# ReLU, projected 8-bit quantisation, and covariance-based channel attention

A Trainium2 kernel in raw Bass, and a series of changes to it. Each change is traced through the code, then its result is given.

The kernel works in three blocks on explicit semaphores. The first applies ReLU, projects each sample on the tensor engine and records per-channel extremes in `pmax` and `pmin`; it stores `NL` samples to `p0_dram` and keeps `RES` = 4 samples in `p_res`. In the second, VectorE quantises tiles of `pt` into `qt` and of `p_res` into `q_res`, ScalarE copies the codes in place while adding them into `qsum`, and the sync engine reloads `pt` and stores codes to `q_dram`. The third block reads the codes into `q8`, converts them to fp16 in `qr`, and forms covariance, attention and the scaled output. Within the second block `p_loaded`, `quantised`, `summed`, `q_stored`, `res_quantised` and `res_stored` pass each buffer from one engine to the next.

## The inputs

The reference program's inputs, by name, type and shape:

~~~text
x: float32 [32, 256, 56, 56]
L0_conv_u: float32 [256, 256]
L0_conv_clampVal: float32 [256]
L1_conv_w_conv1: float32 [256, 256]
L1_conv_g1: float32 [256]
L1_conv_b1: float32 [256]
L1_conv_w_dr: float32 [128, 256]
L1_conv_b_dr: float32 [128]
L1_conv_g_dr: float32 [128]
L1_conv_be_dr: float32 [128]
L1_conv_g_row: float32 [128]
L1_conv_be_row: float32 [128]
L1_conv_w_row: float32 [128, 4, 128]
L1_conv_b_row: float32 [512]
L1_conv_w_fc: float32 [256, 512]
L1_conv_b_fc: float32 [256]
~~~

## The kernel

This version passes the check below. Parts that the changes do not touch are left out, as marked.

~~~python
from contextlib import ExitStack
import concourse.bass as bass
from concourse import mybir
from concourse.alu_op_type import AluOpType as ALU
ACT = mybir.ActivationFunctionType
F32 = mybir.dt.float32
F32R = mybir.dt.float32r
F16 = mybir.dt.float16
U8 = mybir.dt.uint8
AX_X = mybir.AxisListType.X
AX_XY = mybir.AxisListType.XY
P = 128
BANK = 512
BN = 1.0 / (1.0 + 1e-5) ** 0.5
LEVELS = 255.0
HALF = 128.0
TOP = 2.0 ** 15
LIFT = 2.0 ** 14
TINY = 1e-20
def wait_from(eng, semaphore, value):
    if not (isinstance(value, int) and value <= 0):
        eng.wait_ge(semaphore, value)
def layer_kernel(nc, x, u, clamp, w1, g1, b1, wdr, b_dr, g_dr, be_dr, g_row, be_row,
                 w_row, b_row, w_fc, b_fc, out):
    N, C, HH, WW = x.shape
    M = HH * WW
    K = C // P
    J = w_row.shape[1]
    RES = 4
    NL = N - RES
    assert C == 2 * P and wdr.shape[0] == P and NL % 2 == 0 and NL // 2 >= 2 * RES + 3
    x_v = x.rearrange("n (k p) h w -> n p k (h w)", p=P)
    out_v = out.rearrange("n (k p) h w -> n p k (h w)", p=P)
    p0_dram = nc.dram_tensor("p0_scratch", [N, K, P, M], F32, kind="Internal").ap()
    p0_v = p0_dram.rearrange("n k p m -> n p k m")
    q_dram = nc.dram_tensor("q_scratch", [N, P, K, M], U8, kind="Internal").ap()
    with ExitStack() as ctx:
        def sb(name, shape, dt=F32, stack=ctx):
            return stack.enter_context(nc.sbuf_tensor(name, shape, dt))
        def ps(name, shape, stack):
            return stack.enter_context(nc.psum_tensor(name, shape, F32))
        def sem(name):
            return ctx.enter_context(nc.semaphore(name))
        u_sb = sb("u_sb", [P, K, C])
        w1_sb = sb("w1_sb", [P, K, C])
        wdr_sb = sb("wdr_sb", [P, C])
        wrow_sb = sb("wrow_sb", [P, J, P])
        wfc_sb = sb("wfc_sb", [P, K, J * P])
        cv = sb("cv", [P, K])
        ncv = sb("ncv", [P, K])
        g1_sb = sb("g1_sb", [P, K])
# ... lines 52 to 66 left out
        G = BANK // P
# ... lines 68 to 93 left out
        SUBS = 4
        S = M // SUBS
        SC = S // 2
# ... lines 97 to 101 left out
        PER = NL // RES
# ... lines 103 to 110 left out
        with ExitStack() as a:
# ... lines 112 to 122 left out
            def p_psum(k, m):
                return pp[:, k % 2, m, :, 0:SC]
            @block.sync
            def _(sp):
# ... lines 127 to 142 left out
                def load(n, turn, k):
                    sp.wait_ge(split_done, SUBS * (turn - 1) + k + 1)
                    sp.dma_start(xs[:, k], x_v[n, :, :, k * S:(k + 1) * S]).then_inc(x_loaded[k], 16)
                def store(n, k):
                    sp.wait_ge(p_ready, SUBS * n + k + 1)
                    sp.dma_start(p0_v[n, :, :, k * S:(k + 1) * S], po[k]).then_inc(p_stored[k], 16)
                def load_and_store(n_load, n_store, turn, first=False):
                    for k in range(SUBS):
                        load(n_load, turn, k)
                        if k > 0:
                            store(n_store, k - 1)
                        elif not first:
                            store(n_store - 1, SUBS - 1)
                def group(r, more):
                    load_and_store(PER * r + 1, PER * r, (PER + 1) * r + 1, first=True)
                    with sp.Fori(1, PER - 1) as s:
                        load_and_store(PER * r + s + 1, PER * r + s, (PER + 1) * r + s + 1)
                    load_and_store(NL + r, PER * r + PER - 1, (PER + 1) * r + PER)
                    if more:
                        load(PER * r + PER, (PER + 1) * r + PER + 1, 0)
                    store(PER * r + PER - 1, SUBS - 1)
                    if more:
                        for k in range(1, SUBS):
                            load(PER * r + PER, (PER + 1) * r + PER + 1, k)
# ... lines 167 to 170 left out
            def _(act):
                def sample(i):
                    for k in range(SUBS):
                        g = SUBS * i + k
                        act.wait_ge(x_loaded[k], 16 * (i + 1))
                        for m in range(K):
                            last = nc.scalar.activation(xs[:, k, m], xs[:, k, m], ACT.Relu,
                                                        accum_out=xsum[:, m, bass.ds(g, 1)])
                        last.then_inc(relu_done, 1)
                        wait_from(act, mm_done, K * (g - 1))
                        act.wait_ge(relu_done, g + 1)
                        nc.scalar.activation(xh[:, k % 2], xs[:, k], ACT.Copy).then_inc(high_done, 1)
                sample(0)
                with act.Fori(1, N) as i:
                    sample(i)
                for k in range(SUBS):
                    act.wait_ge(p_stored[k], 16 * NL + 16)
                act.wait_ge(params_loaded, 16 * (5 + 4 * K + 5))
                nc.scalar.activation(g1_sb[:], g1_sb[:], ACT.Copy, scale=BN)
                nc.scalar.activation(grow_sb[:], grow_sb[:], ACT.Copy, scale=BN / M)
                nc.scalar.activation(ncv[:], cv[:], ACT.Copy, scale=-1.0)
                for j in range(J):
                    nc.scalar.activation(wfc_t[:, j, 0, :], wrow_sb[:, j, :], ACT.Copy, scale=berow_sb[:, 0:1],
                                         accum_out=rconst[:, j:j + 1])
                nc.scalar.activation(gdr_sb[:], gdr_sb[:], ACT.Copy, scale=BN).then_inc(act_step, 1)
                act.wait_ge(act_step, 1)
                for k in range(K):
# ... lines 198 to 205 left out
            def _(pool):
# ... lines 207 to 211 left out
                def sample(i):
                    for k in range(SUBS):
                        g = SUBS * i + k
                        pool.wait_ge(high_done, g + 1)
                        wait_from(pool, mm_done, K * (g - 1))
                        nc.gpsimd.tensor_tensor(xl[:, k % 2], xs[:, k], xh[:, k % 2].bitcast(F32),
                                                ALU.subtract).then_inc(split_done, 1)
                sample(0)
                with pool.Fori(1, N) as i:
# ... lines 221 to 227 left out
                        def multiply(m, parts, first, final):
                            for n, (lhs, rhs) in enumerate(parts):
                                for c in range(2):
                                    last = nc.tensor.matmul(
                                        pp[:, k % 2, m, c, 0:SC], lhs, rhs[:, c * SC:(c + 1) * SC],
                                        start=first and n == 0, stop=final and n == len(parts) - 1)
                            return last
# ... lines 235 to 247 left out
            def _(dve):
                dve.wait_ge(u_loaded, 16)
                nc.vector.tensor_copy(uh[:], u_sb[:]).then_inc(u_split, 1)
                dve.wait_ge(u_split, 1)
                nc.vector.tensor_tensor(ul[:], u_sb[:], uh[:].bitcast(F32), ALU.subtract).then_inc(u_split, 1)
                def evacuate(g, k, target, last):
                    for m in range(K):
                        dve.wait_ge(mm_done, K * g + m + 1)
                        copy = nc.vector.tensor_scalar(target(m), p_psum(k, m), 0.0, None, ALU.add, ALU.max,
                                                       accum_out=pmax[:, m, bass.ds(g, 1)])
                        if m == K - 1 and last is not None:
                            copy.then_inc(last, 1)
                        nc.vector.tensor_reduce(pmin[:, m, bass.ds(g, 1)], p_psum(k, m), AX_XY,
                                                ALU.min).then_inc(psum_read, 1)
                def stored_sample(n, turn):
                    for k in range(SUBS):
                        dve.wait_ge(p_stored[k], 16 * n + 16)
                        evacuate(SUBS * turn + k, k,
                                 lambda m: po[k][:, m].rearrange("p (c s) -> p c s", c=2), p_ready)
                def resident_sample(r, turn):
                    for k in range(SUBS):
                        evacuate(SUBS * turn + k, k,
                                 lambda m: p_res[:, bass.ds(r, 1), m, k * S:(k + 1) * S].rearrange(
                                     "p o (c s) -> p (o c) s", c=2), None)
                for k in range(SUBS):
                    dve.sem_inc(p_stored[k], 16)
# ... lines 274 to 276 left out
                    resident_sample(r, (PER + 1) * r + PER)
        TILES = 2 * K
        PAIRS = NL // 2
        p_loaded = [sem(f"p_loaded{t}") for t in range(TILES)]
        q_stored = [sem(f"q_stored{s}") for s in range(2)]
        mean_done, shift_done = sem("mean_done"), sem("shift_done")
        res_quantised, res_summed = sem("res_quantised"), sem("res_summed")
        res_stored = [sem(f"res_stored{k}") for k in range(K)]
        quantised, summed = sem("quantised"), sem("summed")
        turned, turned_read = sem("turned"), sem("turned_read")
        scaled_w, scaled_v, abs_done = sem("scaled_w"), sem("scaled_v"), sem("abs_done")
        sums_done, parts_made, weights_done = sem("sums_done"), sem("parts_made"), sem("weights_done")
        rows_made, rows_spread = sem("rows_made"), sem("rows_spread")
        with ExitStack() as b:
            pt = sb("pt", [P, TILES, M], stack=b)
            qt = sb("qt", [P, 2, K, M], U8, stack=b)
            q_res = sb("q_res", [P, K, M], U8, stack=b)
            qa = sb("qa", [P, K], stack=b)
            lo = sb("lo", [P, K], stack=b)
            hi = sb("hi", [P, K], stack=b)
            same = sb("same", [P, K], stack=b)
            ud32, w32, v32 = u_t, w1u_t, wdrg_t
            absw, absv = w1_sb, wdr_sb[:].rearrange("p (k o) -> p k o", k=K)
            absu = u_sb
            diags = wfc_sb[:, 0, 0:3 * P].rearrange("p (n c) -> p n c", n=3)
            row_diags = wfc_sb[:, 1].rearrange("p (n c) -> p n c", n=2 * K)
            scaled_u = u_sb
            shift_ps = ps("shift_ps", [P, BANK], b)
            spread_ps = ps("spread_ps", [P, BANK], b)
            shift, sum_w, plain_bh, sum_v, sum_u = (shift_ps[:, n * K:(n + 1) * K] for n in range(5))
            u_ps = ps("u_ps", [P, K, C], b)
            w1_ps = ps("w1_ps", [P, K, C], b)
            w1u_ps = ps("w1u_ps", [P, K, C], b)
            wdr_ps = ps("wdr_ps", [P, BANK], b)
            wfc_ps = ps("wfc_ps", [P, J, K, P], b)
            rows_ps = u_ps
            block = b.enter_context(nc.Block())
            @block.sync
            def _(sp):
                for k in range(SUBS):
                    sp.wait_ge(p_stored[k], 16 * NL + 16)
                for t in range(TILES):
                    sp.dma_start(pt[:, t], p0_dram[t // K, t % K]).then_inc(p_loaded[t], 16)
                def pair(n, more=True, resident=None):
                    for t in range(TILES):
                        if t % K == K - 1:
                            sp.wait_ge(summed, K * n + t + 1)
                        elif more:
                            sp.wait_ge(quantised, K * n + t + 1)
                        if more:
                            sp.dma_start(pt[:, t], p0_dram[n + 2 + t // K, t % K]).then_inc(p_loaded[t], 16)
                        if t % K == K - 1:
                            sp.dma_start(q_dram[n + t // K], qt[:, t // K]).then_inc(q_stored[t // K], 16)
                            if resident is not None and t == K - 1:
                                i, h = resident
                                sp.dma_start(q_dram[i + NL, :, h], q_res[:, h]).then_inc(res_stored[h], 16)
                pair(0)
                with sp.Fori(0, RES) as i:
                    for h in range(2):
                        pair(4 * i + 2 * h + 2, resident=(i, h))
                with sp.Fori(4 * RES + 2, NL - 2, 2) as n:
                    pair(n)
                pair(NL - 2, more=False)
                for s in range(2):
                    sp.wait_ge(q_stored[s], 16 * PAIRS)
                    sp.wait_ge(res_stored[s], 16 * RES)
            @block.tensor
            def _(pe):
                pe.wait_ge(scaled, 1)
                for k in range(K):
                    for m in range(K):
# ... lines 348 to 373 left out
                for m in range(K):
                    for weights, column, out_sums in ((absw, ones[:, 0:1], sum_w), (w1g_t, None, plain_bh),
                                                      (absu, ones[:, 0:1], sum_u)):
                        for k in range(K):
                            last = nc.tensor.matmul(out_sums[:, m:m + 1], weights[:, k, m * P:(m + 1) * P],
                                                    mn[:, k:k + 1] if column is None else column,
                                                    start=k == 0, stop=k == K - 1)
                last.then_inc(sums_done, 1)
# ... lines 382 to 388 left out
                                            stop=k == K - 1)
                last.then_inc(sums_done, 1)
                pe.wait_ge(parts_made, 1)
                nc.tensor.matmul(spread_ps[:, 0:3 * P], ones[:], diags.rearrange("p n c -> p (n c)"),
                                 start=True, stop=True).then_inc(sums_done, 1)
            @block.scalar
            def _(act):
                act.wait_ge(turned, 1)
                nc.scalar.activation(w1g_t[:], w1_ps[:], ACT.Copy).then_inc(turned_read, 1)
                nc.scalar.activation(u_t[:], u_ps[:], ACT.Copy)
                nc.scalar.activation(wdrg_t[:], wdr_ps[:, 0:K * P].rearrange("p (k o) -> p k o", k=K), ACT.Copy)
                act.wait_ge(turned, 2)
                nc.scalar.activation(wfc_t[:], wfc_ps[:], ACT.Copy)
                def resident_tile(i, h):
                    act.wait_ge(res_quantised, K * i + h + 1)
                    nc.scalar.activation(q_res[:, h], q_res[:, h], ACT.Copy,
                                         accum_out=qsum[:, h, bass.ds(i + NL, 1)]).then_inc(res_summed, 1)
                def two_samples(p):
                    for t in range(TILES):
                        act.wait_ge(quantised, TILES * p + t + 1)
                        nc.scalar.activation(qt[:, t // K, t % K], qt[:, t // K, t % K], ACT.Copy,
                                             accum_out=qsum[:, t % K, bass.ds(2 * p + t // K, 1)]
                                             ).then_inc(summed, 1)
                def round_of_pairs(i):
                    for h in range(2):
                        resident_tile(i, h)
                        two_samples(2 * i + h + 1)
                two_samples(0)
                act.wait_ge(turned, 3)
                nc.scalar.activation(w1u_t[:], w1u_ps[:], ACT.Copy).then_inc(turned_read, 1)
                resident_tile(0, 0)
                two_samples(1)
                act.wait_ge(scaled_w, 1)
                nc.scalar.activation(absu[:], ud32[:], ACT.Abs)
                nc.scalar.activation(absw[:], w32[:], ACT.Abs).then_inc(abs_done, 1)
                resident_tile(0, 1)
# ... lines 425 to 432 left out
            def _(dve):
                steps = [0]
                def settle(ins):
                    steps[0] += 1
                    ins.then_inc(vec_step, 1)
                    dve.wait_ge(vec_step, steps[0])
                dve.wait_ge(relu_done, SUBS * N)
                settle(nc.vector.tensor_reduce(mn[:], xsum[:], AX_X, ALU.add))
                nc.vector.tensor_scalar(mn[:], mn[:], 1.0 / (N * M), None, ALU.mult).then_inc(mean_done, 1)
                nc.vector.tensor_reduce(hi[:], pmax[:], AX_X, ALU.max)
                settle(nc.vector.tensor_reduce(lo[:], pmin[:], AX_X, ALU.min))
                dve.wait_ge(shift_done, 1)
                nc.vector.tensor_tensor(hi[:], hi[:], shift, ALU.subtract)
                settle(nc.vector.tensor_tensor(lo[:], lo[:], shift, ALU.subtract))
                dve.wait_ge(scaled, 1)
                for ext in (hi, lo):
                    settle(nc.vector.tensor_tensor(ext[:], ext[:], ncv[:], ALU.max))
                    settle(nc.vector.tensor_tensor(ext[:], ext[:], cv[:], ALU.min))
                settle(nc.vector.tensor_tensor(hi[:], hi[:], lo[:], ALU.subtract))
                settle(nc.vector.tensor_scalar(same[:], hi[:], 0.0, None, ALU.is_equal))
                nc.vector.tensor_scalar(inv[:], hi[:], 1.0 / LEVELS, None, ALU.mult)
                settle(nc.vector.tensor_tensor(hi[:], hi[:], same[:], ALU.add))
                settle(nc.vector.reciprocal(hi[:], hi[:]))
                nc.vector.tensor_tensor(lo[:], lo[:], shift, ALU.add)
                settle(nc.vector.tensor_scalar(qa[:], hi[:], LEVELS, None, ALU.mult))
                def two_samples(i):
                    for t in range(TILES):
                        dve.wait_ge(p_loaded[t], 16 * (i + 1))
                        if t % K == 0:
                            wait_from(dve, q_stored[t // K], 16 * i)
                        nc.vector.tensor_scalar(qt[:, t // K, t % K], pt[:, t], lo[:, t % K:t % K + 1],
                                                qa[:, t % K:t % K + 1], ALU.subtract, ALU.mult).then_inc(quantised, 1)
                def resident_tile(i, h):
                    wait_from(dve, res_stored[h], 16 * i)
                    nc.vector.tensor_scalar(q_res[:, h:h + 1], p_res[:, bass.ds(i, 1), h], lo[:, h:h + 1],
                                            qa[:, h:h + 1], ALU.subtract, ALU.mult).then_inc(res_quantised, 1)
                def round_of_pairs(i):
                    for h in range(2):
                        resident_tile(i, h)
                        two_samples(2 * i + h + 1)
                two_samples(0)
                dve.wait_ge(turned_read, 2)
                for k in range(K):
                    nc.vector.tensor_scalar(ud32[:, k], u_t[:, k], inv[:, k:k + 1], None, ALU.mult)
                    last = nc.vector.tensor_scalar(w32[:, k], w1u_t[:, k], inv[:, k:k + 1], None, ALU.mult)
                last.then_inc(scaled_w, 1)
                resident_tile(0, 0)
                two_samples(1)
                dve.wait_ge(sums_done, 1)
                settle(nc.vector.tensor_tensor(bh, b1_sb[:], plain_bh, ALU.add))
                settle(nc.vector.tensor_scalar(abs_bh, bh, -1.0, None, ALU.mult))
                settle(nc.vector.tensor_tensor(abs_bh, abs_bh, bh, ALU.max))
                settle(nc.vector.scalar_tensor_tensor(out=s_inv[:], in0=sum_w, scalar=LEVELS, in1=abs_bh,
                                                      op0=ALU.mult, op1=ALU.add))
                settle(nc.vector.tensor_scalar(s_inv[:], s_inv[:], TINY, 1.0 / TOP, ALU.max, ALU.mult))
                nc.vector.reciprocal(s_h[:], s_inv[:])
                settle(nc.vector.tensor_scalar(scale_cy[:, :, 0], sum_u, TINY, 1.0 / HALF, ALU.max, ALU.mult))
                settle(nc.vector.reciprocal(s_y[:], scale_cy[:, :, 0]))
                for n, v in enumerate((s_h, s_y)):
                    for m in range(K):
                        last = nc.vector.tensor_scalar(row_diags[:, K * n + m], ident[:], v[:, m:m + 1], None,
                                                       ALU.mult)
                last.then_inc(rows_made, 1)
                for k in range(K):
                    last = nc.vector.tensor_scalar(v32[:, k], wdrg_t[:, k], s_inv[:, k:k + 1], None, ALU.mult)
                last.then_inc(scaled_v, 1)
                settle(nc.vector.tensor_scalar(abs_bd[:, 0:1], bd[:], -1.0, None, ALU.mult))
                nc.vector.tensor_tensor(abs_bd[:, 0:1], abs_bd[:, 0:1], bd[:], ALU.max)
                resident_tile(0, 1)
                two_samples(2)
                dve.wait_ge(rows_spread, 1)
                for k in range(K):
                    nc.vector.tensor_tensor(w32[:, k], w32[:, k], rows_ps[:, 0], ALU.mult)
                    last = nc.vector.tensor_tensor(scaled_u[:, k], ud32[:, k], rows_ps[:, 1], ALU.mult)
                settle(last)
                nc.vector.tensor_copy(wh[:], w32[:])
                settle(nc.vector.tensor_copy(udh[:], scaled_u[:]))
                nc.vector.tensor_tensor(wl[:], w32[:], wh[:], ALU.subtract)
                nc.vector.tensor_tensor(udl[:], scaled_u[:], udh[:], ALU.subtract)
# ... lines 512 to 522 left out
                for k in range(K):
                    last = nc.vector.scalar_tensor_tensor(out=v32[:, k], in0=v32[:, k], scalar=LIFT,
                                                          in1=spread_ps[:, 0:P], op0=ALU.mult, op1=ALU.mult)
                settle(last)
                settle(nc.vector.tensor_copy(vh[:], v32[:]))
                nc.vector.tensor_tensor(vl[:], v32[:], vh[:], ALU.subtract)
                for t in range(G):
                    nc.vector.tensor_copy(nb[:, t], spread_ps[:, P:2 * P])
# ... lines 531 to 541 left out
        CH = -(-M // BANK)
# ... lines 543 to 546 left out
        LEAD = 2
        Y_LAG = 4
        assert LEAD + Y_LAG < CH
        q_loaded = [sem(f"q_loaded{a}") for a in range(2)]
        out_stored = [sem(f"out_stored{a}") for a in range(2)]
        mean_q, constant_done, bias_done = sem("mean_q"), sem("constant_done"), sem("bias_done")
        q_converted, z_done, z_read = sem("q_converted"), sem("z_done"), sem("z_read")
        hh_done, h_split, d_done, d_read = sem("hh_done"), sem("h_split"), sem("d_done"), sem("d_read")
        gh_done, g_split, cov_done, cov_read = sem("gh_done"), sem("g_split"), sem("cov_done"), sem("cov_read")
        hl_copied, diag_done, spread_done = sem("hl_copied"), sem("diag_done"), sem("spread_done")
        cov_centred, r_summed, r_done = sem("cov_centred"), sem("r_summed"), sem("r_done")
        weighted_done = sem("weighted_done")
        logits_done, att_done, attb_done = sem("logits_done"), sem("att_done"), sem("attb_done")
        y_done, y_free = sem("y_done"), sem("y_free")
        with ExitStack() as c_:
            def cb(name, shape, dt=F32):
                return sb(name, shape, dt, stack=c_)
            q8 = cb("q8", [P, 2, K, M], U8)
            qr = cb("qr", [P, 2, K, M], F16)
            h32 = cb("h32", [P, 2, K, BANK])
            hh = cb("hh", [P, 2, K, BANK], F16)
            hl = cb("hl", [P, 2, K, BANK], F16)
            g32 = cb("g32", [P, G, P])
            gg = cb("gg", [P, 2, G, 2 * P + 2], F16)
            yo = cb("yo", [P, 2, K, M])
            sb_h = cb("sb_h", [P, K])
            hl_sb = cb("hl_sb", [P, P])
            a_sb = cb("a_sb", [P, P])
            s_sb = cb("s_sb", [P, 1])
            dg = cb("dg", [P, P])
            cov_sb = cb("cov_sb", [P, P])
            prod = cb("prod", [P, J, P])
            r0 = cb("r0", [P, J])
            r = cb("r", [P, J])
            weighted = cb("weighted", [P, K, P])
            att = cb("att", [P, K])
            att_cy = cb("att_cy", [P, K, 2])
            cy = scale_cy[:, :, 1]
            z_ps = ps("z_ps", [P, K, BANK], c_)
# ... lines 586 to 590 left out
            def phases(eng, phase):
                phase(0, 0)
                phase(0, 1)
                with eng.Fori(1, N // 2 - 1) as i:
                    phase(i, 0)
                    phase(i, 1)
                phase(N // 2 - 1, 0)
                phase(N // 2 - 1, 1)
                phase(N // 2, 0)
                phase(N // 2, 1)
            def exists(r2, a, back=0, ahead=0):
                first, final = (r2, r2) if isinstance(r2, int) else (1, N // 2 - 2)
                n = 2 * first + a - back + ahead
                n_last = 2 * final + a - back + ahead
                assert (n >= 0) == (n_last >= 0) and (n < N) == (n_last < N)
                return 0 <= n < N
            def first_chunk(r2, a):
                return 2 * CH * r2 + CH * a
            def has(r2, a, s, lag):
                return exists(r2, a, back=-((s - lag) // CH))
            def columns(c):
                return slice(starts[c], starts[c] + widths[c])
            def output_chunk(r2, a, s):
                return first_chunk(r2, a) - CH + s - Y_LAG, 1 - a if s >= Y_LAG else a, (s - Y_LAG) % CH
            @block.sync
            def _(sp):
                def load(n, r2, a):
                    sp.dma_start(q8[:, a], q_dram[n]).then_inc(q_loaded[a], 16)
                load(0, 0, 0)
                load(1, 0, 1)
                def store(n, a, first, end):
                    part = slice(starts[first], starts[end - 1] + widths[end - 1])
                    sp.wait_ge(y_free, K + K * (CH * n + end))
                    sp.dma_start(out_v[n, :, :, part], yo[:, a, :, part]).then_inc(out_stored[a], 16)
                def phase(r2, a):
                    if exists(r2, a, back=1) and exists(r2, a, ahead=1):
                        sp.wait_ge(q_converted, first_chunk(r2, a))
                        load(2 * r2 + a + 1, r2 + a, 1 - a)
                    if exists(r2, a, back=2) and exists(r2, a, back=1):
                        store(2 * r2 + a - 2, a, 0, CH)
# ... lines 631 to 637 left out
            def _(pe):
                pe.wait_ge(mean_q, 1)
                for m in range(K):
                    for k in range(K):
# ... lines 642 to 651 left out
                def phase(r2, a):
                    for s in range(CH):
                        g = first_chunk(r2, a) + s
                        if exists(r2, a):
                            w = widths[s]
                            pe.wait_ge(q_converted, g + 1)
                            for m in range(K):
                                wait_from(pe, z_read, K * (g - 1) + m + 1)
# ... lines 660 to 719 left out
            def _(act):
# ... lines 721 to 724 left out
                def phase(r2, a):
                    for s in range(CH):
                        g = first_chunk(r2, a) + s
                        if exists(r2, a):
# ... lines 729 to 736 left out
                            nc.scalar.activation(hh[:, par, :, 0:w], h32[:, par, :, 0:w],
                                                 ACT.Copy).then_inc(hh_done, 1)
                        n = 2 * r2 + a
                        if s == Y_LAG and exists(r2, a, back=1):
                            act.wait_ge(logits_done, n)
                            act.wait_ge(y_free, K + K * (first_chunk(r2, a) - CH))
# ... lines 743 to 747 left out
                            for m in range(K):
                                last = nc.scalar.activation(att_cy[:, m], scale_cy[:, m], ACT.Copy,
                                                            scale=att[:, m:m + 1])
                            last.then_inc(attb_done, 1)
                            act.wait_ge(attb_done, n)
                            act.wait_ge(out_stored[1 - a], 16 * (r2 + a))
                        if has(r2, a, s, CH + Y_LAG):
                            o, slot, c = output_chunk(r2, a, s)
                            for m in range(K):
                                act.wait_ge(y_done, K * o + m + 1)
                                nc.scalar.activation(yo[:, slot, m, columns(c)], y_ps[:, m, 0:widths[c]],
                                                     ACT.Identity, scale=att_cy[:, m, 0:1],
                                                     bias=att_cy[:, m, 1:2]).then_inc(y_free, 1)
                phases(act, phase)
            @block.vector
            def _(dve):
                steps = [0]
                def settle(ins):
                    steps[0] += 1
                    ins.then_inc(prepare_step, 1)
                    dve.wait_ge(prepare_step, steps[0])
                dve.wait_ge(summed, TILES * PAIRS)
                dve.wait_ge(res_summed, K * RES)
                def convert(a, c):
                    nc.vector.tensor_scalar(qr[:, a, :, columns(c)], q8[:, a, :, columns(c)], HALF, None,
                                            ALU.subtract).then_inc(q_converted, 1)
                settle(nc.vector.tensor_reduce(mq, qsum[:], AX_X, ALU.add))
                nc.vector.tensor_scalar(mq, mq, 1.0 / (N * M), HALF, ALU.mult, ALU.subtract).then_inc(mean_q, 1)
                nc.vector.memset(gg[:], 1.0)
                dve.wait_ge(constant_done, 1)
                nc.vector.tensor_tensor(cy, mn[:], ch_ps[:, 0:K], ALU.subtract).then_inc(constant_done, 1)
                dve.wait_ge(q_loaded[0], 16)
                for c in range(LEAD):
                    convert(0, c)
                dve.wait_ge(constant_done, 3)
                settle(nc.vector.tensor_tensor(bh, b1_sb[:], cov_ps[:, 0:K], ALU.add))
                nc.vector.tensor_tensor(sb_h[:], s_h[:], bh, ALU.mult).then_inc(bias_done, 1)
                def phase(r2, a):
                    n = 2 * r2 + a
                    for s in range(CH):
                        g = first_chunk(r2, a) + s
                        par = (CH * a + s) % 2
                        if s == 1 and exists(r2, a, back=1):
                            dve.wait_ge(cov_done, first_chunk(r2, a))
                            nc.vector.tensor_copy(hl_sb[:], cov_ps[:, P:2 * P]).then_inc(hl_copied, 1)
# ... lines 793 to 795 left out
                            dve.wait_ge(hl_copied, n)
                            nc.vector.tensor_tensor(a_sb[:], cov_ps[:, 0:P], hl_sb[:], ALU.add).then_inc(cov_read, 1)
                        if has(r2, a, s, 1):
                            dw = widths[(s - 1) % CH]
                            dt, dq = -(-dw // P), min(P, dw)
                            dve.wait_ge(d_done, g)
                            nc.vector.scalar_tensor_tensor(out=g32[0:dq, 0:dt], in0=d_ps[0:dq, 1 - par, 0:dt],
                                                           scalar=1.0 / LIFT, in1=nb[0:dq, 0:dt], op0=ALU.mult,
                                                           op1=ALU.max).then_inc(d_read, 1)
                            dve.wait_ge(d_read, g)
                            wait_from(dve, cov_done, g - 2)
                            nc.vector.tensor_copy(gg[0:dq, 1 - par, 0:dt, 0:P], g32[0:dq, 0:dt]).then_inc(gh_done, 1)
                            dve.wait_ge(gh_done, g)
                            nc.vector.tensor_tensor(gg[0:dq, 1 - par, 0:dt, P:2 * P], g32[0:dq, 0:dt],
                                                    gg[0:dq, 1 - par, 0:dt, 0:P], ALU.subtract).then_inc(g_split, 1)
                        if exists(r2, a):
                            w = widths[s]
                            dve.wait_ge(hh_done, g + 1)
                            nc.vector.tensor_tensor(hl[:, par, :, 0:w], h32[:, par, :, 0:w], hh[:, par, :, 0:w],
                                                    ALU.subtract).then_inc(h_split, 1)
                        if s == 2 and exists(r2, a, back=1):
                            dve.wait_ge(spread_done, n)
                            dve.wait_ge(cov_read, n)
                            nc.vector.scalar_tensor_tensor(out=a_sb[:], in0=ch_ps[:, P:2 * P], scalar=s_sb[:, 0:1],
                                                           in1=a_sb[:], op0=ALU.mult,
                                                           op1=ALU.add).then_inc(cov_centred, 1)
                            dve.wait_ge(cov_centred, 2 * n - 1)
                            nc.vector.tensor_tensor(cov_sb[:], ch_ps[:, 0:P], a_sb[:],
                                                    ALU.add).then_inc(cov_centred, 1)
                            dve.wait_ge(cov_centred, 2 * n)
                            for j in range(J):
# ... lines 827 to 830 left out
                            dve.wait_ge(r_summed, n)
                            nc.vector.tensor_tensor(r[:], r0[:], rconst[:], ALU.add).then_inc(r_done, 1)
                        if s == 3 and exists(r2, a, back=1):
                            dve.wait_ge(r_done, n)
# ... lines 835 to 837 left out
                            for j in range(1, J):
                                dve.wait_ge(weighted_done, J * (n - 1) + j)
                                nc.vector.scalar_tensor_tensor(
                                    out=weighted[:], in0=wfc_t[:, j], scalar=r[:, j:j + 1], in1=weighted[:],
                                    op0=ALU.mult, op1=ALU.add).then_inc(weighted_done, 1)
                        if has(r2, a, s, -LEAD):
                            c = (s + LEAD) % CH
# ... lines 845 to 850 left out
_INS = ["x", "L0_conv_u", "L0_conv_clampVal", "L1_conv_w_conv1", "L1_conv_g1", "L1_conv_b1", "L1_conv_w_dr",
        "L1_conv_b_dr", "L1_conv_g_dr", "L1_conv_be_dr", "L1_conv_g_row", "L1_conv_be_row", "L1_conv_w_row",
        "L1_conv_b_row", "L1_conv_w_fc", "L1_conv_b_fc"]
def kernel(**inputs):
# ... lines 855 to 860 left out
    for name in _INS:
        a = _np.ascontiguousarray(inputs[name])
        arrays[f"in_{name}_dram"] = a
        args.append(nc.dram_tensor(f"in_{name}_dram", a.shape, _mybir.dt.from_np(a.dtype), kind="ExternalInput").ap())
    shape = inputs["x"].shape
    args.append(nc.dram_tensor("out_0_dram", shape, _mybir.dt.float32, kind="ExternalOutput").ap())
# ... lines 867 to 870 left out
~~~

## The check

Each version is built for the chip and then run in the instruction-level simulator with its race detector on. The run must end, and the outputs must be finite and agree with the reference within bounds. A version can fail by a data race (a PSUM bank conflict among them), a semaphore race, a deadlock, NaN or inf, wrong values, a read of memory that it has not written, or a refusal by the build. The simulator fills memory that was never written with NaN and refuses most reads of bytes that still belong to an earlier tile.

## Change 1, to the kernel above

~~~diff
--- before.py
+++ after.py
@@ -6,7 +6,7 @@
 F32 = mybir.dt.float32
 F32R = mybir.dt.float32r
 F16 = mybir.dt.float16
-U8 = mybir.dt.uint8
+I8 = mybir.dt.int8
 AX_X = mybir.AxisListType.X
 AX_XY = mybir.AxisListType.XY
 P = 128
@@ -33,7 +33,7 @@
     out_v = out.rearrange("n (k p) h w -> n p k (h w)", p=P)
     p0_dram = nc.dram_tensor("p0_scratch", [N, K, P, M], F32, kind="Internal").ap()
     p0_v = p0_dram.rearrange("n k p m -> n p k m")
-    q_dram = nc.dram_tensor("q_scratch", [N, P, K, M], U8, kind="Internal").ap()
+    q_dram = nc.dram_tensor("q_scratch", [N, P, K, M], I8, kind="Internal").ap()
     with ExitStack() as ctx:
         def sb(name, shape, dt=F32, stack=ctx):
             return stack.enter_context(nc.sbuf_tensor(name, shape, dt))
@@ -289,9 +289,10 @@
         rows_made, rows_spread = sem("rows_made"), sem("rows_spread")
         with ExitStack() as b:
             pt = sb("pt", [P, TILES, M], stack=b)
-            qt = sb("qt", [P, 2, K, M], U8, stack=b)
-            q_res = sb("q_res", [P, K, M], U8, stack=b)
+            qt = sb("qt", [P, 2, K, M], I8, stack=b)
+            q_res = sb("q_res", [P, K, M], I8, stack=b)
             qa = sb("qa", [P, K], stack=b)
+            qb = sb("qb", [P, K], stack=b)
             lo = sb("lo", [P, K], stack=b)
             hi = sb("hi", [P, K], stack=b)
             same = sb("same", [P, K], stack=b)
@@ -319,13 +320,11 @@
                     sp.dma_start(pt[:, t], p0_dram[t // K, t % K]).then_inc(p_loaded[t], 16)
                 def pair(n, more=True, resident=None):
                     for t in range(TILES):
+                        if more:
+                            sp.wait_ge(quantised, K * n + t + 1)
+                            sp.dma_start(pt[:, t], p0_dram[n + 2 + t // K, t % K]).then_inc(p_loaded[t], 16)
                         if t % K == K - 1:
                             sp.wait_ge(summed, K * n + t + 1)
-                        elif more:
-                            sp.wait_ge(quantised, K * n + t + 1)
-                        if more:
-                            sp.dma_start(pt[:, t], p0_dram[n + 2 + t // K, t % K]).then_inc(p_loaded[t], 16)
-                        if t % K == K - 1:
                             sp.dma_start(q_dram[n + t // K], qt[:, t // K]).then_inc(q_stored[t // K], 16)
                             if resident is not None and t == K - 1:
                                 i, h = resident
@@ -455,17 +454,20 @@
                 settle(nc.vector.reciprocal(hi[:], hi[:]))
                 nc.vector.tensor_tensor(lo[:], lo[:], shift, ALU.add)
                 settle(nc.vector.tensor_scalar(qa[:], hi[:], LEVELS, None, ALU.mult))
+                settle(nc.vector.tensor_tensor(qb[:], lo[:], qa[:], ALU.mult))
+                settle(nc.vector.tensor_scalar(qb[:], qb[:], -1.0, -HALF, ALU.mult, ALU.add))
                 def two_samples(i):
                     for t in range(TILES):
                         dve.wait_ge(p_loaded[t], 16 * (i + 1))
                         if t % K == 0:
                             wait_from(dve, q_stored[t // K], 16 * i)
-                        nc.vector.tensor_scalar(qt[:, t // K, t % K], pt[:, t], lo[:, t % K:t % K + 1],
-                                                qa[:, t % K:t % K + 1], ALU.subtract, ALU.mult).then_inc(quantised, 1)
+                        nc.vector.tensor_scalar(qt[:, t // K, t % K], pt[:, t], qa[:, t % K:t % K + 1],
+                                                qb[:, t % K:t % K + 1], ALU.mult, ALU.add).then_inc(quantised, 1)
                 def resident_tile(i, h):
                     wait_from(dve, res_stored[h], 16 * i)
-                    nc.vector.tensor_scalar(q_res[:, h:h + 1], p_res[:, bass.ds(i, 1), h], lo[:, h:h + 1],
-                                            qa[:, h:h + 1], ALU.subtract, ALU.mult).then_inc(res_quantised, 1)
+                    wait_from(dve, res_summed, K * (i - 1) + h + 1)
+                    nc.vector.tensor_scalar(q_res[:, h:h + 1], p_res[:, bass.ds(i, 1), h], qa[:, h:h + 1],
+                                            qb[:, h:h + 1], ALU.mult, ALU.add).then_inc(res_quantised, 1)
                 def round_of_pairs(i):
                     for h in range(2):
                         resident_tile(i, h)
@@ -561,7 +563,7 @@
         with ExitStack() as c_:
             def cb(name, shape, dt=F32):
                 return sb(name, shape, dt, stack=c_)
-            q8 = cb("q8", [P, 2, K, M], U8)
+            q8 = cb("q8", [P, 2, K, M], I8)
             qr = cb("qr", [P, 2, K, M], F16)
             h32 = cb("h32", [P, 2, K, BANK])
             hh = cb("hh", [P, 2, K, BANK], F16)
@@ -769,10 +771,9 @@
                 dve.wait_ge(summed, TILES * PAIRS)
                 dve.wait_ge(res_summed, K * RES)
                 def convert(a, c):
-                    nc.vector.tensor_scalar(qr[:, a, :, columns(c)], q8[:, a, :, columns(c)], HALF, None,
-                                            ALU.subtract).then_inc(q_converted, 1)
+                    nc.vector.tensor_copy(qr[:, a, :, columns(c)], q8[:, a, :, columns(c)]).then_inc(q_converted, 1)
                 settle(nc.vector.tensor_reduce(mq, qsum[:], AX_X, ALU.add))
-                nc.vector.tensor_scalar(mq, mq, 1.0 / (N * M), HALF, ALU.mult, ALU.subtract).then_inc(mean_q, 1)
+                nc.vector.tensor_scalar(mq, mq, 1.0 / (N * M), None, ALU.mult).then_inc(mean_q, 1)
                 nc.vector.memset(gg[:], 1.0)
                 dve.wait_ge(constant_done, 1)
                 nc.vector.tensor_tensor(cy, mn[:], ch_ps[:, 0:K], ALU.subtract).then_inc(constant_done, 1)
~~~

The change stores the quantised codes as signed int8, folds the offset into a new `qb`, drops the `HALF` subtractions after quantisation, and splits the waits in `pair`. Two things are to be checked: whether the codes, `qr` and `mq` all carry the same offset and fit int8, and whether each reload of `pt` and store of `qt` or `q_res` follows the last access it depends on.

`qb` is built as `lo * qa`, then multiplied by -1.0 with `-HALF` added, so `p * qa + qb` equals `(p - lo) * qa - 128`. `qa` is 255 over the channel's range as limited by `ncv` and `cv`, so codes 0 to 255 become -128 to 127, the int8 interval. Both instructions go through `settle`, which waits for completion before `two_samples` reads `qb`. `convert` now copies the code and `mq` is the plain mean of `qsum`, so `qr` and `mq` both carry the same -128 that the removed subtractions supplied.

In `pair`, `quantised` at `K * n + t + 1` counts VectorE's read of `pt[:, t]`, which frees that tile for its reload. The `qt` stores at t = 1 and 3 wait for `summed` at 2n + 2 and 2n + 4, after ScalarE's in-place copies. The `q_res` store in `pair(2)` follows `summed` 6. ScalarE, strict FIFO by the Trainium skill's "PSUM — Partial Sum Buffer", places `resident_tile(0, 0)` between counts 4 and 5. VectorE rewrites `qt` after `q_stored`, and `q_res` after `res_stored` and `res_summed`.

Verdict: it passes the check.

Result: the version passed the check.

## Change 2, on top of change 1

~~~diff
--- before.py
+++ after.py
@@ -461,11 +461,11 @@
                         dve.wait_ge(p_loaded[t], 16 * (i + 1))
                         if t % K == 0:
                             wait_from(dve, q_stored[t // K], 16 * i)
+                        wait_from(dve, summed, TILES * (i - 1) + t + 1)
                         nc.vector.tensor_scalar(qt[:, t // K, t % K], pt[:, t], qa[:, t % K:t % K + 1],
                                                 qb[:, t % K:t % K + 1], ALU.mult, ALU.add).then_inc(quantised, 1)
                 def resident_tile(i, h):
                     wait_from(dve, res_stored[h], 16 * i)
-                    wait_from(dve, res_summed, K * (i - 1) + h + 1)
                     nc.vector.tensor_scalar(q_res[:, h:h + 1], p_res[:, bass.ds(i, 1), h], qa[:, h:h + 1],
                                             qb[:, h:h + 1], ALU.mult, ALU.add).then_inc(res_quantised, 1)
                 def round_of_pairs(i):
~~~

The change adds a wait on `summed` before each `qt` write in the vector engine's `two_samples` and removes the wait on `res_summed` from its `resident_tile`. Two things are to be checked: whether `res_stored` alone orders the rewrite of `q_res` after the scalar engine's access to it, and whether the `summed` value awaited is always reached without a cycle of waits.

VectorE's `resident_tile(1, 0)` waits for `res_stored[0]` at 16. That store is issued in `pair(2)` at t = 1, after `summed` reaches 2 * 2 + 1 + 1 = 6. ScalarE's order is `two_samples(0)` for counts 1 to 4, `resident_tile(0, 0)`, then `two_samples(1)` for 5 to 8. Its queue is strict FIFO (the Trainium skill's "PSUM — Partial Sum Buffer"), so count 6 comes after the in-place copy of `q_res[:, 0]`. For h = 1 the store in `pair(4)` waits for 10, and `resident_tile(0, 1)` follows count 8. `round_of_pairs` keeps this order for later `i`, so `res_stored` already covers both the sum and the store.

At pass `i` the added wait asks for `summed` at 4(i - 1) + 1 to 4(i - 1) + 4 for t = 0 to 3; at i = 0 these are -3 to 0 and are skipped. The earlier `q_stored[0]` wait covers a store issued after 4(i - 1) + 2, and `q_stored[1]` one issued after 4(i - 1) + 4. Each new value is therefore already reached when its wait is met, and no new edge can close a cycle.

Verdict: it passes the check.

Result: the version passed the check.

## Change 3, on top of change 2

~~~diff
--- before.py
+++ after.py
@@ -291,6 +291,7 @@
             pt = sb("pt", [P, TILES, M], stack=b)
             qt = sb("qt", [P, 2, K, M], I8, stack=b)
             q_res = sb("q_res", [P, K, M], I8, stack=b)
+            unused = sb("unused", [P, M], I8, stack=b)
             qa = sb("qa", [P, K], stack=b)
             qb = sb("qb", [P, K], stack=b)
             lo = sb("lo", [P, K], stack=b)
@@ -320,15 +321,15 @@
                     sp.dma_start(pt[:, t], p0_dram[t // K, t % K]).then_inc(p_loaded[t], 16)
                 def pair(n, more=True, resident=None):
                     for t in range(TILES):
+                        if more or t % K == K - 1:
+                            sp.wait_ge(quantised, K * n + t + 1)
                         if more:
-                            sp.wait_ge(quantised, K * n + t + 1)
                             sp.dma_start(pt[:, t], p0_dram[n + 2 + t // K, t % K]).then_inc(p_loaded[t], 16)
+                        if resident is not None and t == 0:
+                            i, h = resident
+                            sp.dma_start(q_dram[i + NL, :, h], q_res[:, h]).then_inc(res_stored[h], 16)
                         if t % K == K - 1:
-                            sp.wait_ge(summed, K * n + t + 1)
                             sp.dma_start(q_dram[n + t // K], qt[:, t // K]).then_inc(q_stored[t // K], 16)
-                            if resident is not None and t == K - 1:
-                                i, h = resident
-                                sp.dma_start(q_dram[i + NL, :, h], q_res[:, h]).then_inc(res_stored[h], 16)
                 pair(0)
                 with sp.Fori(0, RES) as i:
                     for h in range(2):
@@ -400,12 +401,12 @@
                 nc.scalar.activation(wfc_t[:], wfc_ps[:], ACT.Copy)
                 def resident_tile(i, h):
                     act.wait_ge(res_quantised, K * i + h + 1)
-                    nc.scalar.activation(q_res[:, h], q_res[:, h], ACT.Copy,
+                    nc.scalar.activation(unused[:], q_res[:, h], ACT.Copy,
                                          accum_out=qsum[:, h, bass.ds(i + NL, 1)]).then_inc(res_summed, 1)
                 def two_samples(p):
                     for t in range(TILES):
                         act.wait_ge(quantised, TILES * p + t + 1)
-                        nc.scalar.activation(qt[:, t // K, t % K], qt[:, t // K, t % K], ACT.Copy,
+                        nc.scalar.activation(unused[:], qt[:, t // K, t % K], ACT.Copy,
                                              accum_out=qsum[:, t % K, bass.ds(2 * p + t // K, 1)]
                                              ).then_inc(summed, 1)
                 def round_of_pairs(i):
@@ -466,6 +467,7 @@
                                                 qb[:, t % K:t % K + 1], ALU.mult, ALU.add).then_inc(quantised, 1)
                 def resident_tile(i, h):
                     wait_from(dve, res_stored[h], 16 * i)
+                    wait_from(dve, res_summed, K * (i - 1) + h + 1)
                     nc.vector.tensor_scalar(q_res[:, h:h + 1], p_res[:, bass.ds(i, 1), h], qa[:, h:h + 1],
                                             qb[:, h:h + 1], ALU.mult, ALU.add).then_inc(res_quantised, 1)
                 def round_of_pairs(i):
~~~

The change sends the summing copies' output to a new buffer `unused`, lets `pair` store `qt` and `q_res` after `quantised` alone, moves the `q_res` store to `t == 0`, and restores the `res_summed` wait. Two things are to be checked: whether `quantised` at `t == 0` implies that `q_res[:, h]` is written, and whether `qt` and `q_res` are rewritten only after both their readers.

The `q_res` store at t = 0 of `pair(4 * i + 2 * h + 2)` waits for `quantised` at 8i + 4h + 5, the first tile of pass 2i + h + 1. VectorE, a strict FIFO, issues `resident_tile(i, h)` before that pass, so `q_res[:, h]` is written. Rewrites of `qt` wait for `q_stored`, the store's reader, and for `summed`, the sum's reader. Rewrites of `q_res` wait for `res_stored` and `res_summed`. Both places hold.

The new buffer decides. `unused` is one `[P, M]` tile, and ScalarE's `two_samples(0)` writes the whole of it at t = 0 and again at t = 1. The second copy waits only for `quantised` at 2. VectorE gives that count without waiting for `summed` 1, because at i = 0 its `wait_from(dve, summed, ...)` value is -4 + 2 = -2 and is skipped.

ScalarE overlaps back-to-back ACTIVATEs, and no wait between them holds the second until the first write has ended, so the two writes to `unused` race. The diff that declares `unused` adds no read of it; on a chip the outputs would be unharmed.

Verdict: it fails with a data race.

Result: the version failed with a data race.

~~~text
RaceCondition: Single-core race (core 0)
WRITE(unused) without proper synchronization with prior op WRITE(unused) which is Activation instruction #405, but this WRITE is only synchronized with Activation instructions through #400.
Prior Instruction I-1525 : ACT Activation wait:S[quantised]>=1 out=[dt.int8@unused_set:[[3136, 128], [1, 3136]], dt.float32@qsum_set:[[64, 128], [1, 1]]] in=[dt.int8@qt_set:[[12544, 128], [1, 3136]], 0, 1, 0] func=ActivationFunctionType.Copy  update:S[summed]++1
Current Instruction I-1527 : ACT Activation wait:S[quantised]>=2 out=[dt.int8@unused_set:[[3136, 128], [1, 3136]], dt.float32@qsum_set+32:[[64, 128], [1, 1]]] in=[dt.int8@qt_set+3136:[[12544, 128], [1, 3136]], 0, 1, 0] func=ActivationFunctionType.Copy  update:S[summed]++1
~~~

## Change 4, to the kernel above

~~~diff
--- before.py
+++ after.py
@@ -319,9 +319,7 @@
                     sp.dma_start(pt[:, t], p0_dram[t // K, t % K]).then_inc(p_loaded[t], 16)
                 def pair(n, more=True, resident=None):
                     for t in range(TILES):
-                        if t % K == K - 1:
-                            sp.wait_ge(summed, K * n + t + 1)
-                        elif more:
+                        if more or t % K == K - 1:
                             sp.wait_ge(quantised, K * n + t + 1)
                         if more:
                             sp.dma_start(pt[:, t], p0_dram[n + 2 + t // K, t % K]).then_inc(p_loaded[t], 16)
~~~

The change makes `pair` wait on `quantised` for every tile where it waits, replacing the `summed` wait that came before the last tile of each sample. Two things are to be checked: whether each store from `qt` and `q_res` is ordered against the scalar engine's in-place copy of the same bytes, and whether the vector engine rewrites those buffers only after that copy has ended.

In `pair(0)` at t = 1 the sync engine now waits for `quantised` at 2, reloads `pt[:, 1]` and stores `qt[:, 0]`. VectorE alone raises `quantised`. ScalarE's `two_samples(0)` is released by `quantised` 1 to copy `qt[:, 0, 0]` onto itself, and it reports the end of that write through `summed` 1. The store awaits no `summed` count, so it can read `qt[:, 0]` while the copy is still writing it. The `q_res` store in `pair(2)` likewise waits for `quantised` 6 and not for ScalarE's copy of `q_res[:, 0]`.

VectorE's rewrite of `qt` at pass 4 waits for `p_loaded[0]` at 80 and `q_stored[0]` at 64, and both now follow `quantised` alone. `q_res` depends on `res_stored` in the same way. This is a second fault: ScalarE could sum the next pass's codes or write old ones over them, which would harm the outputs on a chip.

The store in `pair(0)` precedes any rewrite, because the rewrite waits for its `q_stored` count. The first conflict is therefore this read of `qt` against ScalarE's write.

Verdict: it fails with a data race.

Result: the version failed with a data race.

~~~text
RaceCondition: Single-core race (core 0)
READ(qt) without proper synchronization with prior op WRITE(qt) which is Activation instruction #405, but this READ is only synchronized with Activation instructions through #400. The current op is SDMA packets on HWDGE queue of SP (qSPDynamicHW) engines 0,1,2,3,4,5,6,7,8,9,10,11,12,13,14,15 (#265 on engine 0).
Prior Instruction I-1525 : ACT Activation wait:S[quantised]>=1 out=[dt.uint8@qt_set:[[12544, 128], [1, 3136]], dt.float32@qsum_set:[[64, 128], [1, 1]]] in=[dt.uint8@qt_set:[[12544, 128], [1, 3136]], 0, 1, 0] func=ActivationFunctionType.Copy  update:S[summed]++1
[cut]
~~~
